# A change to a kernel

A Trainium2 kernel in raw Bass. Each change is traced through the code before it is run; then its result is given, and at the end why.

## The inputs

From the reference program:

~~~python
kernel_name = 'mk_vit_tower_cls_d1_tok_img1024_r4_cda388'
~~~

The reference program's inputs, by name, type and shape:

~~~text
x: float32 [32, 3, 96, 96]
cls_tok: float32 [1, 1, 256]
L0_tok_W: float32 [256, 768]
L0_tok_b: float32 [256]
L0_attn_Wq: float32 [256, 256]
L0_attn_Wk: float32 [256, 256]
L0_attn_Wv: float32 [256, 256]
L0_attn_Wo: float32 [256, 256]
L0_attn_bo: float32 [256]
L0_attn_betas: float32 [1, 4, 1, 1]
L0_attn_mem: float32 [4, 64, 64]
L0_attn_z: float32 [4, 64, 1]
L0_ffn_shared_w1: float32 [1024, 256]
L0_ffn_shared_w2: float32 [256, 1024]
L0_ffn_experts_w1: float32 [8, 1024, 256]
L0_ffn_experts_w2: float32 [8, 256, 1024]
L0_ffn_gate_w: float32 [8, 256]
~~~

## The kernel

This version passes the check below. Parts that the changes do not touch are left out, as marked.

~~~python
# ... lines 1 to 3 stand in the diff
ALU = mybir.AluOpType
ACT = mybir.ActivationFunctionType
F32 = mybir.dt.float32
F16 = mybir.dt.float16
U32 = mybir.dt.uint32
I32 = mybir.dt.int32
AX_X = mybir.AxisListType.X
P = 128
IMAGES, SEQ, D = 32, 37, 256
PER_TILE = 3
T = PER_TILE * SEQ
NT = -(-IMAGES // PER_TILE)
TOKENS = IMAGES * SEQ
LAST = TOKENS - (NT - 1) * T
HEADS, HD = 4, 64
KC = D // P
PATCH = 768
PC = PATCH // P
# ... lines 22 to 28 stand in the diff
CHUNK = 1024
CHUNKS = 4
EW = CHUNKS * 2 * CHUNK
# ... lines 32 to 37 stand in the diff
    with ExitStack() as ctx:
        def sb(name, shape, dt=F32):
            return ctx.enter_context(nc.sbuf_tensor(name, shape, dt))
        def sem(name):
            return ctx.enter_context(nc.semaphore(name))
# ... lines 43 to 49 stand in the diff
        top_at = sb("top_at", [P, NT, 8], U32)
        gates = sb("gates", [P, 2, NT])
        gate_gap = sb("gate_gap", [P, 2, NT])
        slot_gate = sb("slot_gate", [P, SLOT_TILES])
        gather_id = sb("gather_id", [P, SLOT_TILES], U32)
        add_id = sb("add_id", [P, SLOT_TILES], U32)
        expert_of = sb("expert_of", [P, SLOT_TILES], I32)
        slot_rows = sb("slot_rows", [P, 4, 2 * D], F16)
        x_t = sb("x_t", [P, 2, 4 * P], F16)
        act_out = sb("act_out", [P, 2, 512])
        hid_hi = sb("hid_hi", [P, 2, HIDDEN], F16)
        hid_lo = sb("hid_lo", [P, 2, HIDDEN], F16)
        y = sb("y", [P, 3, D])
        space = weights[:, EARLY * EW:].bitcast(F32)
        used = [0]
        def part(*dims):
# ... lines 66 to 73 left out
            if len(dims) == 3:
# ... lines 75 to 81 stand in the diff
        s_ob = part(D)
# ... lines 83 to 85 left out
        s_mem = part(KC, P)
# ... lines 87 to 93 stand in the diff
        xln_t = part(2, KC, T)
# ... lines 95 to 98 left out
        prob = part(2, HEADS * T)
        prob_t = part(2, HEADS * T)
# ... lines 101 to 112 stand in the diff
        newton = part(4)
# ... lines 114 to 130 left out
        s_dummy = sb("s_dummy", [P, 1])
        s_lower = sb("s_lower", [P, 8, 8])
# ... lines 133 to 139 stand in the diff
        tiles_cmp = temp[:, 448:528].rearrange("p (a b) -> p a b", b=10)
        tri = temp[:, 528:592].rearrange("p (a b) -> p a b", b=8)
# ... lines 142 to 149 left out
        attn_in = sem("attn_in")
# ... lines 151 to 157 stand in the diff
        embed_ready = sem("embed_ready")
# ... lines 159 to 167 left out
        xln_t_ready = sem("xln_t_ready")
        qk_ready = sem("qk_ready")
        v_ready = sem("v_ready")
        qk_copied = sem("qk_copied")
        v_copied = sem("v_copied")
# ... lines 173 to 182 left out
        dens_ready = sem("dens_ready")
# ... lines 184 to 187 left out
        h2_ready = sem("h2_ready")
        row_hi_ready = sem("row_hi_ready")
        row_lo_ready = sem("row_lo_ready")
        x2_turned = sem("x2_turned")
        x2_t_ready = sem("x2_t_ready")
        logits_ready = sem("logits_ready")
        gap_ready = sem("gap_ready")
        gap_exp = sem("gap_exp")
        top_done = sem("top_done")
# ... lines 197 to 208 left out
        experts_known = sem("experts_known")
        w_hi = sem("w_hi")
        w_lo = sem("w_lo")
        slot_rows_in = [sem(f"slot_rows_in{i}") for i in range(4)]
        x_turned = sem("x_turned")
        x_t_ready = sem("x_t_ready")
        hid_ready = sem("hid_ready")
        hid_acted = sem("hid_acted")
        hi_ready = sem("hi_ready")
        lo_ready = sem("lo_ready")
        y_ready = sem("y_ready")
        y_half = sem("y_half")
        y_scaled = sem("y_scaled")
        shared_out = [sem(f"shared_out{i}") for i in range(3)]
        added = sem("added")
# ... lines 224 to 239 stand in the diff
            if n >= len(LATE_COUNTS):
                return range(0)
            first = FRONT_CHUNKS + sum(LATE_COUNTS[:n])
            return range(first, first + LATE_COUNTS[n])
        def wait_split(eng, chunks):
            eng.wait_ge(w_lo, chunks)
        def pair_of(c, w):
            both = weights[:, bass.ds(2 * CHUNK * c, 2 * CHUNK)]
# ... lines 248 to 259 left out
        def _(sp):
# ... lines 261 to 290 left out
            for step in range(STEPS + 1):
# ... lines 292 to 297 left out
                if 0 <= t < NT:
                    m = T if t < NT - 1 else LAST
# ... lines 300 to 306 stand in the diff
        def _(pe):
            def scores(t):
                pe.wait_ge(qk_copied, t + 1)
# ... lines 310 to 324 left out
            def turn_prob(t):
                pe.wait_ge(prob_ready, t + 1)
                if t >= 1:
                    pe.wait_ge(prob_t_ready, t)
                for hd in range(HEADS):
                    mm = nc.tensor.transpose(bank[2][0:T, hd * T:(hd + 1) * T],
                                             prob[0:T, t % 2, hd * T:(hd + 1) * T], s_id[0:T, 0:T])
                mm.then_inc(prob_turned, 1)
            def turn_attn(t):
                pe.wait_ge(attn_ready, t + 1)
                if t >= 1:
                    pe.wait_ge(attn_t_ready, t)
                if t >= 2:
                    pe.wait_ge(x2_t_ready, t - 1)
                for k in range(KC):
                    mm = nc.tensor.transpose(bank[3][:, k * T:(k + 1) * T],
                                             attn[0:T, t % 2, k * P:(k + 1) * P], s_id[0:T, 0:T])
                mm.then_inc(attn_turned, 1)
# ... lines 343 to 354 left out
            def embed(t):
# ... lines 356 to 365 left out
                mm.then_inc(embed_ready, 1)
            def turn_rows(t):
                pe.wait_ge(row_lo_ready, t + 1)
                pe.wait_ge(attn_t_ready, min(t + 2, NT))
                if t >= 1:
# ... lines 371 to 377 stand in the diff
                if t >= 1:
                    pe.wait_ge(qk_copied, t)
# ... lines 380 to 392 left out
            def mix_values(t):
# ... lines 394 to 401 left out
                for k in range(KC):
                    nc.tensor.matmul(bank[7][0:T, D + k * P:D + (k + 1) * P], sq[:, t % 3, k],
                                     s_mem[:, k], start=True, stop=True)
                pe.wait_ge(xln_t_ready, min(t + 3, NT))
                for k in range(KC):
                    mm = nc.tensor.matmul(bank[1][0:T, 2 * k:2 * k + 2], sq[:, t % 3, k],
                                          s_z[:, k], start=True, stop=True)
                mm.then_inc(mixed_ready, 1)
            def project_out(t):
                pe.wait_ge(attn_t_ready, t + 1)
                pe.wait_ge(h_ready, min(t + 5, NT))
                if t >= 1:
                    pe.wait_ge(h2_ready, t)
                for k in range(KC):
                    mm = nc.tensor.matmul(bank[4][0:T, D:2 * D], attn_t[:, t % 2, k], s_wo[:, k],
                                          start=(k == 0), stop=(k == KC - 1))
                mm.then_inc(wo_ready, 1)
            def logits(t):
                pe.wait_ge(x2_t_ready, t + 1)
                if t == 0:
                    pe.wait_ge(gate_pair_ready, 1)
# ... lines 423 to 438 stand in the diff
                    turn_xln(s - 1)
# ... lines 440 to 449 left out
                if 0 <= s - 5 < NT:
                    turn_rows(s - 5)
                if 0 <= s - 3 < NT:
# ... lines 453 to 458 stand in the diff
                pe.wait_ge(ones_ready, 1)
# ... lines 460 to 467 left out
            def inverse():
                pe.wait_ge(tables_ready, 1)
                pe.wait_ge(tile_values_ready, 1)
                for a in range(2 * NT):
                    mm = nc.tensor.matmul(bank[7][:, 0:5 * SLOT_TILES], in_row[0:T, a],
# ... lines 473 to 485 stand in the diff
                        col = (4 * half_ + c) * P
                        for k in range(KC):
                            for w, x in ((0, 0), (0, 1), (1, 0)):
                                mm = nc.tensor.matmul(
                                    o, weights[:, bass.ds(base + 2 * k * CHUNK + 2 * (col - col % D)
                                                          + w * D + col % D, P)],
# ... lines 492 to 561 stand in the diff
            def exps(t):
# ... lines 563 to 583 left out
            def copy_attn_t(t):
# ... lines 585 to 587 left out
                nc.scalar.copy(attn_t[:, t % 2].rearrange("p a b -> p (a b)"),
# ... lines 589 to 597 stand in the diff
                act.wait_ge(qk_ready, t + 1)
                if t >= 2:
                    act.wait_ge(scores_ready, t - 1)
                nc.scalar.copy(qk_t[:, t % 2].rearrange("p a b -> p (a b)"),
                               bank[5][:, 0:4 * T]).then_inc(qk_copied, 1)
# ... lines 603 to 614 left out
            def norm1(t):
# ... lines 616 to 618 left out
                nc.scalar.activation(xln[0:T, t % 2], h[0:T, t % RING], ACT.Identity,
                                     scale=rstd[0:T, t % 2:t % 2 + 1],
                                     bias=shift[0:T, t % 2:t % 2 + 1]).then_inc(xln_ready, 1)
            def norm2(t):
# ... lines 623 to 630 stand in the diff
            def exp_gap(t):
# ... lines 632 to 637 stand in the diff
                    nc.scalar.activation(keep[0:T, HEADS:], s_beta[0:T], ACT.Exp,
                                         scale=-1.0).then_inc(beta_exp, 1)
# ... lines 640 to 645 stand in the diff
                    copy_attn_t(s - 4)
# ... lines 647 to 656 left out
                    norm2(s - 4)
# ... lines 658 to 683 stand in the diff
            for q in range(4):
                act.wait_ge(h2_stored[q], 16 * len(range(q, NT, 4)))
            def late_hi(n):
# ... lines 687 to 714 stand in the diff
            def link(ins):
                steps_done[0] += 1
                ins.then_inc(pool_step, 1)
                pool.wait_ge(pool_step, steps_done[0])
            def inv_std(t, src, done, slot, scale):
# ... lines 720 to 728 left out
                nc.gpsimd.tensor_scalar(shift[0:T, slot:slot + 1], y_, mv[0:T, slot, 0:1], -1.0,
                                        ALU.mult, ALU.mult).then_inc(done, 1)
            def q_terms(t):
                pool.wait_ge(q_tanh_ready, t + 1)
                if t >= 1:
                    pool.wait_ge(sq_ready, t)
# ... lines 735 to 740 stand in the diff
            for s in range(STEPS):
                if s < NT:
# ... lines 743 to 746 left out
                    if s >= RING:
                        pool.wait_ge(h2_ready, s - RING + 1)
                    nc.gpsimd.tensor_tensor(h_bo[0:T, s % RING], h[0:T, s % RING], s_ob[0:T],
                                            ALU.add).then_inc(h_bo_ready, 1)
                if 0 <= s - 1 < NT:
# ... lines 752 to 768 stand in the diff
                        for n, value in enumerate((s_tid[0:T], *(gate_parts[0:T, q, k] for q in range(3)))):
                            last = nc.gpsimd.tensor_tensor(
                                in_tile[0:T, at, n], in_tile[0:T, at, 4],
# ... lines 772 to 786 stand in the diff
            for j in range(SLOT_TILES):
                pool.wait_ge(y_scaled, NT + j + 1)
# ... lines 789 to 797 left out
        def _(dve):
            steps_done = [0]
            def link(ins):
                steps_done[0] += 1
                ins.then_inc(dve_step, 1)
                dve.wait_ge(dve_step, steps_done[0])
            def max_score(t):
                dve.wait_ge(scores_ready, t + 1)
                for odd in range(2):
                    last = nc.vector.tensor_reduce(
                        neg_max[0:T, t % 2, 2 * odd:2 * odd + 2],
                        bank[7 * odd][0:T, 0:2 * T].rearrange("p (a b) -> p a b", b=T), AX_X, ALU.max,
                        negate=True)
                last.then_inc(max_ready, 1)
# ... lines 812 to 853 left out
            def residual(t):
                dve.wait_ge(wo_ready, t + 1)
                dve.wait_ge(h_bo_ready, t + 1)
                if t >= 4:
                    dve.wait_ge(row_hi_ready, t - 3)
                    dve.wait_ge(h2_stored[t % 4], 16 * (t // 4))
                nc.vector.tensor_tensor(h2[0:T, t % 4], bank[4][0:T, D:2 * D], h_bo[0:T, t % RING],
                                        ALU.add).then_inc(h2_ready, 1)
                dve.wait_ge(h2_ready, t + 1)
# ... lines 863 to 869 stand in the diff
                dve.wait_ge(logits_ready, t + 1)
                link(nc.vector.tensor_scalar(logit[0:T], bank[6][0:T, D:D + EXPERTS],
                                             1.0 / (X_SCALE * W_SCALE), None, ALU.mult))
                link(nc.vector.max(top[0:T, t], logit[0:T]))
                nc.vector.max_index(top_at[0:T, t], top[0:T, t], logit[0:T]).then_inc(top_done, 1)
                nc.vector.tensor_tensor(gate_gap[0:T, 0, t:t + 1], top[0:T, t, 1:2], top[0:T, t, 0:1],
                                        ALU.subtract).then_inc(gap_ready, 1)
            def split_lo(c):
                dve.wait_ge(w_hi, c + 1)
# ... lines 879 to 886 stand in the diff
                    link(nc.vector.tensor_scalar(keep[0:T, 0:HEADS], keep[0:T, HEADS:], 1.0, None, ALU.add))
# ... lines 888 to 908 left out
                if 0 <= s - 1 < NT:
# ... lines 910 to 915 stand in the diff
            dve.wait_ge(top_done, NT)
# ... lines 917 to 922 left out
            link(nc.vector.memset(member[0:T, NT:NT + 1], 0.0))
# ... lines 924 to 934 stand in the diff
                link(nc.vector.tensor_tensor(
# ... lines 936 to 985 left out
            def fill_rows(k):
                at = slice(k * NT, (k + 1) * NT)
                last = nc.vector.tensor_tensor(
                    in_row[0:T, at], over(s_iota[0:T].rearrange("p (a b) -> p a b", a=1), NT, P),
                    over(slot_f[0:T, 2, at].rearrange("p (a b) -> p a b", b=1), NT, P), ALU.is_equal)
                if k:
                    last.then_inc(tables_ready, 1)
                else:
                    link(last)
            def slot_tables():
# ... lines 996 to 1000 left out
                nc.vector.scalar_tensor_tensor(out=add_id[:], in0=vacant[:], scalar=s_dummy[:, 0:1],
                                               in1=bank[7][:, 0:n], op0=ALU.mult,
                                               op1=ALU.add).then_inc(slots_known, 1)
                link(nc.vector.tensor_reduce(
# ... lines 1005 to 1079 stand in the diff
    import ml_dtypes
# ... lines 1081 to 1098 left out
        at = slice(HD * (hd % 2), HD * (hd % 2) + HD)
# ... lines 1100 to 1123 left out
        before=(tok[:, None] < tok[None, :]).astype(np.float16), valid=valid, token_id=token_id,
# ... lines 1125 to 1137 left out
~~~

## The check

Each version is built for the chip and then run in the instruction-level simulator with its race detector on. The run must end, and the outputs must be finite and agree with the reference within bounds. A version can fail by a data race, a semaphore race, a deadlock, NaN or inf, wrong values, a read of memory that it has not written, or a refusal by the build. The simulator fills memory that was never written with NaN and refuses most reads of bytes that still belong to an earlier tile.

## Change 1, to the kernel above

~~~diff
--- before.py
+++ after.py
@@ -1,3 +1,4 @@
+import functools
 from contextlib import ExitStack
 import concourse.bass as bass
 from concourse import mybir
@@ -22,7 +23,6 @@
 EXPERTS, HIDDEN = 8, 1024
 HC = HIDDEN // P
 SLOT_TILES = (2 * TOKENS + EXPERTS * (P - 1)) // P
-LOADED = 13
 EPS = 1e-5
 ROUND = 1.5 * 2.0 ** 23
 X_SCALE, W_SCALE, H_SCALE, G_SCALE = 64.0, 64.0, 16.0, 2.0 ** 14
@@ -32,6 +32,10 @@
 STAGES = 6
 EARLY = 4
 RING = 5
+ROWS = 4
+XS = T + 1
+BESIDE = 5
+FIRST = NT
 def build(nc, patches, w_embed, embed_bias, w_qk, w_v, w_o, out_bias, betas, mem, z, w_ffn, w_gate,
           ident, ident16, causal, before, valid, token_id, dummy_id, lower, iota, steps, out):
     x_rows = nc.dram_tensor("x_rows", [NT * T, 2 * D], F16, kind="Internal").ap()
@@ -43,7 +47,8 @@
         bank = [ctx.enter_context(nc.psum_tensor(f"bank{i}", [P, 512], F32)) for i in range(8)]
         weights = sb("weights", [P, (EXPERTS + 1) * EW], F16)
         stage = sb("stage", [P, STAGES, CHUNK])
-        rows = sb("rows", [P, NT, 2 * D], F16)
+        rows = sb("rows", [P, ROWS, 2 * D], F16)
+        x2_t = sb("x2_t", [P, NT, 4 * XS], F16)
         id16 = sb("id16", [P, P], F16)
         gate_pair = sb("gate_pair", [P, KC, 2, EXPERTS], F16)
         top = sb("top", [P, NT, 8])
@@ -75,7 +80,10 @@
                 return ap.rearrange("p (a b c) -> p a b c", b=dims[1], c=dims[2])
             return ap
         s_we = part(PC, D)
+        s_patch = part(2, PC, T)
         s_wqk = part(KC, 4, P)
+        assert used[0] <= EW // 2
+        used[0] = EW // 2
         s_wv = part(KC, D)
         s_wo = part(KC, D)
         s_eb = part(D)
@@ -87,7 +95,6 @@
         s_z = part(KC, 2)
         s_wg = part(KC, EXPERTS)
         keep = part(2 * HEADS)
-        s_patch = part(2, PC, T)
         h = part(RING, D)
         h_bo = part(RING, D)
         xln = part(2, D)
@@ -101,12 +108,11 @@
         neg_max = part(2, HEADS)
         mix = part(4, 2 * HEADS)
         share = part(2 * HEADS)
-        read = sb("read", [P, D])[:]
+        read = part(D)
         attn = part(2, D)
         attn_t = part(2, KC, T)
         xln2 = part(2, D)
         h2 = part(4, D)
-        x2_t = part(2, 4 * T // 2)
         stats = part(2, 6)
         mv = part(4, 2)
         rstd = part(4)
@@ -133,7 +139,7 @@
         s_iota = sb("s_iota", [P, P])
         s_steps = sb("s_steps", [P, 10])
         top_f = sb("top_f", [P, 2, NT])
-        temp = y[:].rearrange("p a b -> p (a b)")
+        temp = prob.rearrange("p a b -> p (a b)")
         rank = temp[:, 0:96].rearrange("p (a b) -> p a b", b=8)
         pick = temp[:, 96:272].rearrange("p (k a b) -> p k a b", k=2, b=8)
         prod = temp[:, 272:448].rearrange("p (k a b) -> p k a b", k=2, b=8)
@@ -151,7 +157,7 @@
         route_in = sem("route_in")
         patches_in = [sem(f"patches_in{i}") for i in range(2)]
         stage_in = [sem(f"stage_in{i}") for i in range(STAGES)]
-        rows_out = sem("rows_out")
+        rows_out = [sem(f"rows_out{i}") for i in range(ROWS)]
         h2_stored = [sem(f"h2_stored{i}") for i in range(4)]
         dummy_zero = sem("dummy_zero")
         dummy_out = sem("dummy_out")
@@ -224,16 +230,19 @@
         def staged(eng, c):
             eng.wait_ge(stage_in[c % STAGES], 16 * (c // STAGES + 1))
         NCHUNK = (EXPERTS + 1) * CHUNKS
-        FRONT_CHUNKS = EARLY * CHUNKS
         STEPS = NT + 5
+        STEP_CHUNKS = [0] + [2] * 5 + [1] * 10
+        EARLY_CHUNKS = EARLY * CHUNKS
+        FRONT_CHUNKS = sum(STEP_CHUNKS)
+        assert len(STEP_CHUNKS) == STEPS and sum(STEP_CHUNKS[:FIRST + 1]) == EARLY_CHUNKS
+        assert FRONT_CHUNKS == EARLY_CHUNKS + CHUNKS
         def chunks_at(step):
-            first, last = 1, STEPS - 1
-            if not first <= step < last:
+            if not 0 <= step < STEPS:
                 return range(0)
-            return range(FRONT_CHUNKS * (step - first) // (last - first),
-                         FRONT_CHUNKS * (step + 1 - first) // (last - first))
-        LATE_SHARED = [0] + [1] * 10
-        LATE_SLOT = [2, 2, 2, 2, 1, 1, 0]
+            first = sum(STEP_CHUNKS[:step])
+            return range(first, first + STEP_CHUNKS[step])
+        LATE_SHARED = [0] * 7 + [1] * 4
+        LATE_SLOT = [2, 2, 2, 2, 2, 2, 0]
         LATE_COUNTS = LATE_SHARED + LATE_SLOT
         assert FRONT_CHUNKS + sum(LATE_COUNTS) == NCHUNK
         def late_at(n):
@@ -300,7 +309,7 @@
                     sp.wait_ge(h2_ready, t + 1)
                     sp.dma_start(out[t * T:t * T + m], h2[0:m, t % 4]).then_inc(h2_stored[t % 4], 16)
                     sp.wait_ge(row_lo_ready, t + 1)
-                    sp.dma_start(x_rows[t * T:(t + 1) * T], rows[0:T, t]).then_inc(rows_out, 16)
+                    sp.dma_start(x_rows[t * T:(t + 1) * T], rows[0:T, t % ROWS]).then_inc(rows_out[t % ROWS], 16)
             for c in range(FRONT_CHUNKS, NCHUNK):
                 load_chunk(c)
         @block.tensor
@@ -371,7 +380,7 @@
                     pe.wait_ge(x2_t_ready, t)
                 for q in range(4):
                     mm = nc.tensor.transpose(bank[3][:].bitcast(F16)[:, q * 128:q * 128 + T],
-                                             rows[0:T, t, q * P:(q + 1) * P], id16[0:T, 0:T])
+                                             rows[0:T, t % ROWS, q * P:(q + 1) * P], id16[0:T, 0:T])
                 mm.then_inc(x2_turned, 1)
             def project(t):
                 pe.wait_ge(xln_t_ready, t + 1)
@@ -423,16 +432,47 @@
                 pe.wait_ge(v_copied, min(t + 5, NT))
                 if t >= 1:
                     pe.wait_ge(top_done, t)
-                turned = x2_t[:, t % 2].bitcast(F16)
                 prods = [(0, 0), (0, 1), (1, 0)]
                 for k in range(KC):
                     for n, (a, b) in enumerate(prods):
                         q = 2 * a + k
-                        mm = nc.tensor.matmul(bank[6][0:T, D:D + EXPERTS], turned[:, q * T:(q + 1) * T],
+                        mm = nc.tensor.matmul(bank[6][0:T, D:D + EXPERTS], x2_t[:, t, q * XS:q * XS + T],
                                               gate_pair[:, k, b], start=(k == 0 and n == 0),
                                               stop=(k == KC - 1 and n == 2))
                 mm.then_inc(logits_ready, 1)
-            for s in range(STEPS):
+            def shared_up(n, half_, to):
+                if n == 0 and half_ == 0:
+                    pe.wait_ge(qk_copied, NT)
+                    wait_split(pe, CHUNKS)
+                if 0 < n < BESIDE or half_:
+                    pe.wait_ge(hid_acted, 2 * n + half_)
+                pe.wait_ge(x2_t_ready, n + 1)
+                for c in range(4):
+                    col = (4 * half_ + c) * P
+                    for k in range(KC):
+                        for w, x in ((0, 0), (0, 1), (1, 0)):
+                            at = 2 * k * CHUNK + 2 * (col - col % D) + w * D + col % D
+                            mm = nc.tensor.matmul(
+                                bank[to][:, c * P:c * P + T], weights[:, at:at + P],
+                                x2_t[:, n, (2 * x + k) * XS:(2 * x + k) * XS + T],
+                                start=(k == 0 and w + x == 0), stop=(k == 1 and w == 1))
+                mm.then_inc(hid_ready, 1)
+            def shared_down(n, half_, to):
+                pe.wait_ge(lo_ready, 2 * n + half_ + 1)
+                if half_ == 0:
+                    pe.wait_ge(v_copied, NT)
+                    if n >= 1:
+                        pe.wait_ge(y_scaled, n if n <= BESIDE else n - 1)
+                for c in range(4 * half_, 4 * half_ + 4):
+                    at = 2 * KC * CHUNK + c * 2 * D
+                    for hid, w in ((hid_hi, 0), (hid_hi, 1), (hid_lo, 0)):
+                        mm = nc.tensor.matmul(bank[to][0:T, 0:D], hid[:, n % 2, c * P:c * P + T],
+                                              weights[:, at + w * D:at + (w + 1) * D],
+                                              start=(c == 0 and hid is hid_hi and w == 0),
+                                              stop=(c == HC - 1 and hid is hid_lo))
+                if half_:
+                    mm.then_inc(y_ready, 1)
+            for s in range(FIRST + 1):
                 if 0 <= s - 3 < NT:
                     turn_prob(s - 3)
                 if 0 <= s - 1 < NT:
@@ -453,6 +493,34 @@
                     mix_values(s - 3)
                 if 0 <= s - 5 < NT:
                     logits(s - 5)
+            shared_up(0, 0, 5)
+            turn_prob(FIRST - 2)
+            shared_up(0, 1, 5)
+            turn_attn(FIRST - 3)
+            scores(FIRST - 1)
+            shared_down(0, 0, 6)
+            project_out(FIRST - 3)
+            turn_rows(FIRST - 4)
+            shared_down(0, 1, 6)
+            logits(FIRST - 4)
+            mix_values(FIRST - 2)
+            shared_up(1, 0, 5)
+            for s in range(FIRST + 2, STEPS):
+                n = s - FIRST
+                if s - 3 < NT:
+                    turn_prob(s - 3)
+                shared_up(n - 1, 1, 5)
+                if s - 4 < NT:
+                    turn_attn(s - 4)
+                if s - 3 < NT:
+                    mix_values(s - 3)
+                shared_down(n - 1, 0, 6)
+                if s - 4 < NT:
+                    project_out(s - 4)
+                turn_rows(s - 5)
+                shared_down(n - 1, 1, 6)
+                logits(s - 5)
+                shared_up(n, 0, 5)
             def ranks():
                 pe.wait_ge(members_ready, 1)
                 pe.wait_ge(route_in, 7 * 16)
@@ -473,13 +541,13 @@
                                           in_tile[0:T, a].rearrange("p c b -> p (c b)"),
                                           start=(a == 0), stop=(a == 2 * NT - 1))
                 mm.then_inc(inverse_ready, 1)
-            def turn(n, b, src, m):
+            def turn(j, src):
                 for q in range(4):
-                    mm = nc.tensor.transpose(bank[4][:].bitcast(F16)[:, q * P:q * P + m],
-                                             src[0:m, q * P:(q + 1) * P], id16[0:m, 0:m])
+                    mm = nc.tensor.transpose(bank[4][:].bitcast(F16)[:, q * P:(q + 1) * P],
+                                             src[:, q * P:(q + 1) * P], id16[:])
                 mm.then_inc(x_turned, 1)
             def up(n, b, m, base):
-                pe.wait_ge(x_t_ready, n + 1)
+                pe.wait_ge(x_t_ready, n - NT + 1)
                 for half_ in range(2):
                     for c in range(4):
                         o = bank[2 * b + half_][:, c * P:c * P + m]
@@ -492,70 +560,61 @@
                                     x_t[:, b, (2 * x + k) * P:(2 * x + k) * P + m],
                                     start=(k == 0 and w + x == 0), stop=(k == 1 and w == 1))
                     mm.then_inc(hid_ready, 1)
-            def down(n, b, m, base):
+            def down(n, b, m, base, halfway=None):
                 for c in range(HC):
                     if c % 4 == 0:
                         pe.wait_ge(lo_ready, 2 * n + c // 4 + 1)
+                    if c == 4 and halfway:
+                        halfway()
                     at = base + 2 * KC * CHUNK + c * 2 * D
                     nc.tensor.matmul(bank[5 + b][0:m, :], hid_hi[:, b, c * P:c * P + m],
                                      weights[:, bass.ds(at, 2 * D)], start=(c == 0), stop=False)
                     mm = nc.tensor.matmul(bank[5 + b][0:m, 0:D], hid_lo[:, b, c * P:c * P + m],
                                           weights[:, bass.ds(at, D)], start=False, stop=(c == HC - 1))
                 mm.then_inc(y_ready, 1)
-            pe.wait_ge(h2_ready, NT)
-            turn(0, 0, rows[:, 0], T)
+            def both_up(n):
+                for half_ in range(2):
+                    shared_up(n, half_, 2 * (n % 2) + half_)
+            def both_down(n):
+                for half_ in range(2):
+                    shared_down(n, half_, 6 if n < BESIDE else 5 + n % 2)
+            shared_up(BESIDE - 1, 1, 5)
             pe.wait_ge(attn_ready, NT)
-            pe.wait_ge(x2_t_ready, NT)
-            wait_split(pe, CHUNKS)
-            up(0, 0, T, 0)
+            both_up(BESIDE)
             ranks()
-            turn(1, 1, rows[:, 1], T)
-            up(1, 1, T, 0)
-            turn(2, 0, rows[:, 2], T)
-            down(0, 0, T, 0)
-            def shared_pair(n):
-                for b in range(2):
-                    up(n + b, b, T, 0)
-                    turn(n + b + 1, 1 - b, rows[:, bass.ds(n + b + 1, 1)].rearrange("p a b -> p (a b)"), T)
-                    down(n + b - 1, 1 - b, T, 0)
-            with pe.Fori(1, 3) as i:
-                shared_pair(2 * i)
-            inverse()
-            with pe.Fori(3, (NT - 1) // 2) as i:
-                shared_pair(2 * i)
-            up(NT - 1, 0, T, 0)
-            def experts(first):
-                return nc.values_load_multi_w_load_instructions(
-                    expert_of[0:1, first:min(first + LOADED, SLOT_TILES)],
-                    engines=[mybir.EngineType.PE], min_val=EW, max_val=EXPERTS * EW,
+            both_down(BESIDE - 1)
+            for n in range(BESIDE + 1, NT - 1):
+                both_up(n)
+                if n == NT - 2:
+                    inverse()
+                both_down(n - 1)
+            both_up(NT - 1)
+            base_of = {}
+            def know(j):
+                base_of[j] = nc.values_load_multi_w_load_instructions(
+                    expert_of[0:1, j:j + 1], engines=[mybir.EngineType.PE], min_val=EW, max_val=EXPERTS * EW,
                     skip_runtime_bounds_check_because="an expert's number is clamped to 1..EXPERTS where "
-                                                      "expert_of is written")[1]
-            base_of = {}
-            def know(first):
-                for i, value in enumerate(experts(first)):
-                    base_of[first + i] = value
-            def rows_of(j, r, quad):
-                pe.wait_ge(slot_rows_in[r], 16 * (quad + 1))
-                turn(NT + j, (NT + r) % 2, slot_rows[:, r], P)
-            rows_of(0, 0, 0)
-            down(NT - 2, 1, T, 0)
+                                                      "expert_of is written")[1][0]
+            def rows_of(j):
+                pe.wait_ge(slot_rows_in[j % 4], 16 * (j // 4 + 1))
+                turn(j, slot_rows[:, j % 4])
+            rows_of(0)
+            both_down(NT - 2)
             pe.wait_ge(experts_known, 1)
             know(0)
+            know(1)
             wait_split(pe, 2 * CHUNKS)
             up(NT, NT % 2, P, base_of[0])
-            rows_of(1, 1, 0)
-            down(NT - 1, 0, T, 0)
-            def slot_step(j, r, quad_next):
+            rows_of(1)
+            both_down(NT - 1)
+            for j in range(1, SLOT_TILES):
                 if j < EXPERTS:
                     wait_split(pe, (j + 2) * CHUNKS)
-                up(NT + j, (NT + r) % 2, P, base_of[j])
-                if (j + 1) % LOADED == 0 and j + 1 < SLOT_TILES:
-                    know(j + 1)
-                if quad_next is not None:
-                    rows_of(j + 1, (r + 1) % 4, quad_next)
-                down(NT + j - 1, (NT + r + 1) % 2, P, base_of[j - 1])
-            for j in range(1, SLOT_TILES):
-                slot_step(j, j % 4, (j + 1) // 4 if j + 1 < SLOT_TILES else None)
+                up(NT + j, (NT + j) % 2, P, base_of[j])
+                if j + 1 < SLOT_TILES:
+                    rows_of(j + 1)
+                down(NT + j - 1, (NT + j - 1) % 2, P, base_of[j - 1],
+                     functools.partial(know, j + 1) if j + 1 < SLOT_TILES else None)
             down(NT + SLOT_TILES - 1, (NT + SLOT_TILES - 1) % 2, P, base_of[SLOT_TILES - 1])
         @block.scalar
         def _(act):
@@ -589,9 +648,7 @@
                                bank[3][:, 0:KC * T]).then_inc(attn_t_ready, 1)
             def copy_x2_t(t):
                 act.wait_ge(x2_turned, t + 1)
-                if t >= 2:
-                    act.wait_ge(logits_ready, t - 1)
-                nc.scalar.copy(x2_t[:, t % 2].bitcast(F16).rearrange("p (a b) -> p a b", b=T),
+                nc.scalar.copy(x2_t[:, t].rearrange("p (a b) -> p a b", b=XS)[:, :, 0:T],
                                bank[3][:].bitcast(F16)[:, 0:512].rearrange("p (a b) -> p a b", b=128)[:, :, 0:T]
                                ).then_inc(x2_t_ready, 1)
             def copy_qkv(t):
@@ -623,8 +680,11 @@
                 act.wait_ge(rstd2, t + 1)
                 if t >= 2:
                     act.wait_ge(row_lo_ready, t - 1)
+                if t >= ROWS:
+                    act.wait_ge(x2_turned, t - ROWS + 1)
+                    act.wait_ge(rows_out[t % ROWS], 16 * (t // ROWS))
                 at = slice(2 + t % 2, 3 + t % 2)
-                for dst in (xln2[0:T, t % 2], rows[0:T, t, 0:D]):
+                for dst in (xln2[0:T, t % 2], rows[0:T, t % ROWS, 0:D]):
                     last = nc.scalar.activation(dst, h2[0:T, t % 4], ACT.Identity, scale=rstd[0:T, at],
                                                 bias=shift[0:T, at])
                 last.then_inc(row_hi_ready, 1)
@@ -632,6 +692,17 @@
                 act.wait_ge(gap_ready, t + 1)
                 nc.scalar.activation(gate_gap[0:T, 1, t:t + 1], gate_gap[0:T, 0, t:t + 1],
                                      ACT.Exp).then_inc(gap_exp, 1)
+            def silu(n, half_, m, src):
+                act.wait_ge(hid_ready, 2 * n + half_ + 1)
+                if n >= 1:
+                    act.wait_ge(lo_ready, 2 * n + half_ - 1)
+                d_ = act_out[:, half_].rearrange("p (a b) -> p a b", b=P)[:, :, 0:m]
+                s_ = bank[src][:].rearrange("p (a b) -> p a b", b=P)[:, :, 0:m]
+                nc.scalar.activation(d_, s_, ACT.Silu,
+                                     scale=1.0 / (X_SCALE * W_SCALE)).then_inc(hid_acted, 1)
+            def both_silu(n, m):
+                for half_ in range(2):
+                    silu(n, half_, m, 2 * (n % 2) + half_)
             for s in range(STEPS):
                 if s == 2:
                     act.wait_ge(attn_in, 7 * 16)
@@ -640,6 +711,8 @@
                     nc.scalar.mul(gate_pair[:, :, 0], s_wg, W_SCALE).then_inc(gate_hi, 1)
                 if 0 <= s - 3 < NT:
                     copy_prob_t(s - 3)
+                if s > FIRST:
+                    silu(s - FIRST - 1, 1, T, 5)
                 if 0 <= s - 1 < NT:
                     copy_xln_t(s - 1)
                 if 0 <= s - 4 < NT:
@@ -658,26 +731,13 @@
                 if 0 <= s - 5 < NT:
                     exp_gap(s - 5)
                 for c in chunks_at(s):
+                    if c == EARLY_CHUNKS:
+                        act.wait_ge(embed_ready, NT)
+                        act.wait_ge(qk_ready, NT)
                     split_hi(c)
-            def copy_x_t(n, b, m, first=False):
-                act.wait_ge(x_turned, n + 1)
-                if not first:
-                    act.wait_ge(hid_ready, 2 * n - 2)
-                v_ = bank[4][:].bitcast(F16)[:, 0:4 * P].rearrange("p (a b) -> p a b", b=P)
-                d_ = x_t[:, b].rearrange("p (a b) -> p a b", b=P)
-                nc.scalar.copy(d_[:, :, 0:m], v_[:, :, 0:m]).then_inc(x_t_ready, 1)
-            def silu(n, b, m, first=False):
-                for half_ in range(2):
-                    act.wait_ge(hid_ready, 2 * n + half_ + 1)
-                    if not first:
-                        act.wait_ge(lo_ready, 2 * n + half_ - 1)
-                    d_ = act_out[:, half_].rearrange("p (a b) -> p a b", b=P)[:, :, 0:m]
-                    s_ = bank[2 * b + half_][:].rearrange("p (a b) -> p a b", b=P)[:, :, 0:m]
-                    nc.scalar.activation(d_, s_, ACT.Silu,
-                                         scale=1.0 / (X_SCALE * W_SCALE)).then_inc(hid_acted, 1)
-            copy_x_t(0, 0, T, first=True)
-            silu(0, 0, T, first=True)
-            copy_x_t(1, 1, T, first=True)
+                if s >= FIRST:
+                    silu(s - FIRST, 0, T, 5)
+            silu(BESIDE - 1, 1, T, 5)
             act.wait_ge(wo_ready, NT)
             act.wait_ge(logits_ready, NT)
             act.wait_ge(row_lo_ready, NT)
@@ -687,28 +747,27 @@
                 for c in late_at(n):
                     if c == EXPERTS * CHUNKS:
                         act.wait_ge(inverse_ready, 1)
+                    if c == FRONT_CHUNKS:
+                        act.wait_ge(experts_known, 1)
                     split_hi(c)
-            for t in range(1, NT - 1):
-                silu(t, t % 2, T)
-                copy_x_t(t + 1, (t + 1) % 2, T)
-                late_hi(t)
-            silu(NT - 1, 0, T)
-            copy_x_t(NT, 1, P)
-            late_hi(NT - 1)
+            def copy_x_t(j):
+                act.wait_ge(x_turned, j + 1)
+                if j >= 2:
+                    act.wait_ge(hid_ready, 2 * (NT + j) - 2)
+                nc.scalar.copy(x_t[:, (NT + j) % 2], bank[4][:].bitcast(F16)[:, 0:4 * P]).then_inc(x_t_ready, 1)
+            for n in range(BESIDE, NT):
+                both_silu(n, T)
+                if n == NT - 1:
+                    copy_x_t(0)
+                late_hi(n)
             for j in range(len(LATE_SLOT) + len(LATE_SLOT) % 2):
-                silu(NT + j, (NT + j) % 2, P)
-                copy_x_t(NT + j + 1, (NT + j + 1) % 2, P)
+                both_silu(NT + j, P)
+                copy_x_t(j + 1)
                 late_hi(NT + j)
-            with act.Fori(len(LATE_SLOT) // 2 + len(LATE_SLOT) % 2, (SLOT_TILES - 2) // 2) as i:
-                for r in range(2):
-                    n = 2 * i + r + NT
-                    silu(n, (NT + r) % 2, P)
-                    copy_x_t(n + 1, (NT + r + 1) % 2, P)
-            n = NT + (SLOT_TILES - 2) // 2 * 2
-            for n in range(n, NT + SLOT_TILES):
-                silu(n, n % 2, P)
-                if n + 1 < NT + SLOT_TILES:
-                    copy_x_t(n + 1, (n + 1) % 2, P)
+            for j in range(len(LATE_SLOT) + len(LATE_SLOT) % 2, SLOT_TILES):
+                both_silu(NT + j, P)
+                if j + 1 < SLOT_TILES:
+                    copy_x_t(j + 1)
         @block.gpsimd
         def _(pool):
             steps_done = [0]
@@ -735,6 +794,12 @@
                 nc.gpsimd.tensor_scalar(q_num, q_min[:, t % 2], 1.0, 1.0, ALU.mult, ALU.add)
                 nc.gpsimd.tensor_scalar(q_den, q_min[:, t % 2], -1.0, 1.0, ALU.mult,
                                         ALU.add).then_inc(q_terms_ready, 1)
+            def add_shared(t):
+                m = T if t < NT - 1 else LAST
+                pool.wait_ge(h2_stored[t % 4], 16 * (t // 4 + 1))
+                pool.wait_ge(y_scaled, t + 1)
+                pool.dma_start(out[t * T:t * T + m], y[0:m, t % 3],
+                               accum_op=ALU.add).then_inc(shared_out[t % 3], 16)
             link(nc.gpsimd.memset(half[:], -0.5))
             nc.gpsimd.memset(y[:, 2], 0.0).then_inc(dummy_zero, 1)
             nc.gpsimd.memset(ones[:], 1.0).then_inc(ones_ready, 1)
@@ -752,17 +817,17 @@
                     q_terms(s - 1)
                 if 0 <= s - 4 < NT:
                     inv_std(s - 4, stats2, rstd2, 2 + s % 2, X_SCALE)
+                if s > FIRST:
+                    add_shared(s - FIRST - 1)
             def gather(j):
                 if j >= 4:
-                    pool.wait_ge(x_turned, NT + j - 3)
+                    pool.wait_ge(x_turned, j - 3)
                 nc.gpsimd.indirect_dma_start(
                     out=slot_rows[:, j % 4], out_offset=None, in_=x_rows,
                     in_offset=bass.IndirectOffsetOnAxis(ap=gather_id[:, j:j + 1], axis=0)
                 ).then_inc(slot_rows_in[j % 4], 16)
-            for q in range(4):
-                pool.wait_ge(h2_stored[q], 16 * len(range(q, NT, 4)))
-            for t in range(NT):
-                if t == 2:
+            for t in range(BESIDE - 1, NT):
+                if t == BESIDE + 1:
                     pool.wait_ge(tile_hots_ready, 1)
                     for k in range(2):
                         at = slice(k * NT, (k + 1) * NT)
@@ -772,15 +837,13 @@
                                 value.rearrange("p (a b) -> p a b", b=1).broadcast_to([T, NT, SLOT_TILES]),
                                 ALU.mult)
                     last.then_inc(tile_values_ready, 1)
-                if t == 7:
+                if t == NT - 3:
                     pool.wait_ge(slots_known, 1)
-                    pool.wait_ge(rows_out, 16 * NT)
+                    for q in range(ROWS):
+                        pool.wait_ge(rows_out[q], 16 * len(range(q, NT, ROWS)))
                     for j in range(4):
                         gather(j)
-                m = T if t < NT - 1 else LAST
-                pool.wait_ge(y_scaled, t + 1)
-                pool.dma_start(out[t * T:t * T + m], y[0:m, t % 3],
-                               accum_op=ALU.add).then_inc(shared_out[t % 3], 16)
+                add_shared(t)
             for q in range(3):
                 pool.wait_ge(shared_out[q], 16 * len(range(q, NT, 3)))
             pool.wait_ge(dummy_out, 16)
@@ -863,7 +926,7 @@
                 layer_stats(h2[0:T, t % 4], 2 + t % 2, stats2)
             def row_lo(t):
                 dve.wait_ge(row_hi_ready, t + 1)
-                nc.vector.tensor_tensor(rows[0:T, t, D:2 * D], xln2[0:T, t % 2], rows[0:T, t, 0:D],
+                nc.vector.tensor_tensor(rows[0:T, t % ROWS, D:2 * D], xln2[0:T, t % 2], rows[0:T, t % ROWS, 0:D],
                                         ALU.subtract).then_inc(row_lo_ready, 1)
             logit = sb("logit", [P, 8])
             def top2(t):
@@ -879,8 +942,30 @@
                 nc.vector.scalar_tensor_tensor(out=lo_of(c), in0=staged_of(c), scalar=W_SCALE,
                                                in1=hi_of(c), op0=ALU.mult,
                                                op1=ALU.subtract).then_inc(w_lo, 1)
+            def split_half(n, half_, m):
+                dve.wait_ge(hid_acted, 2 * n + half_ + 1)
+                if n >= 2 and half_ == 0:
+                    dve.wait_ge(y_ready, n - 1)
+                src = act_out[:, half_].rearrange("p (a b) -> p a b", b=P)[:, :, 0:m]
+                def four(ap):
+                    return ap[:, n % 2, half_ * 512:half_ * 512 + 512].rearrange(
+                        "p (a b) -> p a b", b=P)[:, :, 0:m]
+                nc.vector.tensor_scalar(four(hid_hi), src, H_SCALE, None, ALU.mult).then_inc(hi_ready, 1)
+                dve.wait_ge(hi_ready, 2 * n + half_ + 1)
+                nc.vector.scalar_tensor_tensor(out=four(hid_lo), in0=src, scalar=H_SCALE,
+                                               in1=four(hid_hi), op0=ALU.mult,
+                                               op1=ALU.subtract).then_inc(lo_ready, 1)
+            def split_hidden(n, m):
+                for half_ in range(2):
+                    split_half(n, half_, m)
+            def shared_y(t):
+                dve.wait_ge(y_ready, t + 1)
+                if t >= 3:
+                    dve.wait_ge(shared_out[t % 3], 16 * (t // 3))
+                nc.vector.tensor_scalar(y[0:T, t % 3], bank[6 if t < BESIDE else 5 + t % 2][0:T, 0:D],
+                                        1.0 / (H_SCALE * W_SCALE), None, ALU.mult).then_inc(y_scaled, 1)
             dve.wait_ge(consts_in, 5 * 16)
-            for s in range(STEPS):
+            for s in range(FIRST + 1):
                 if s == 3:
                     dve.wait_ge(attn_in, 7 * 16)
                     dve.wait_ge(beta_exp, 1)
@@ -910,6 +995,27 @@
                     finish_sq(s - 1)
                 if 0 <= s - 4 < NT:
                     row_lo(s - 4)
+            dve.wait_ge(dummy_out, 16)
+            for s in range(FIRST + 1, STEPS):
+                n = s - FIRST
+                split_half(n - 1, 0, T)
+                if s - 2 < NT:
+                    max_score(s - 2)
+                for c in chunks_at(s - 1):
+                    split_lo(c)
+                split_half(n - 1, 1, T)
+                if s > FIRST + 1 and s - 3 < NT:
+                    combine(s - 3)
+                if s - 4 < NT:
+                    residual(s - 4)
+                shared_y(n - 1)
+                top2(s - 5)
+                if s == FIRST + 1:
+                    combine(s - 3)
+                if s - 4 < NT:
+                    row_lo(s - 4)
+            for c in chunks_at(STEPS - 1):
+                split_lo(c)
             def over(ap, *dims):
                 return ap.broadcast_to([T, *dims])
             dve.wait_ge(route_in, 7 * 16)
@@ -924,11 +1030,12 @@
             nc.vector.tensor_tensor(member[0:T, 0:NT], prod[0:T, 0],
                                     over(s_valid[0:T].rearrange("p (a b) -> p a b", b=1), NT, 8),
                                     ALU.mult).then_inc(members_ready, 1)
-            def find_slots():
+            def gate_values():
                 dve.wait_ge(gap_exp, NT)
                 link(nc.vector.tensor_scalar(gates[0:T, 1], gate_gap[0:T, 1], 1.0, None, ALU.add))
                 link(nc.vector.reciprocal(gates[0:T, 0], gates[0:T, 1]))
                 link(nc.vector.tensor_tensor(gates[0:T, 1], gates[0:T, 0], gate_gap[0:T, 1], ALU.mult))
+            def find_slots():
                 dve.wait_ge(ranks_ready, 1)
                 link(nc.vector.tensor_copy(rank[0:T], bank[7][0:T, 0:(NT + 1) * 8].rearrange(
                     "p (a b) -> p a b", b=8)))
@@ -1005,75 +1112,51 @@
                     gate_sum[:], bank[7][:, n:4 * n].rearrange("p (a b) -> p b a", b=n), AX_X, ALU.add))
                 link(nc.vector.tensor_scalar(slot_gate[:], gate_sum[:],
                                              1.0 / (G_SCALE * H_SCALE * W_SCALE), None, ALU.mult))
-            def split_hidden(n, b, m, first=False):
-                for half_ in range(2):
-                    dve.wait_ge(hid_acted, 2 * n + half_ + 1)
-                    if not first and half_ == 0:
-                        dve.wait_ge(y_ready, n - 1)
-                    src = act_out[:, half_].rearrange("p (a b) -> p a b", b=P)[:, :, 0:m]
-                    def four(ap):
-                        return ap[:, b, half_ * 512:half_ * 512 + 512].rearrange(
-                            "p (a b) -> p a b", b=P)[:, :, 0:m]
-                    nc.vector.tensor_scalar(four(hid_hi), src, H_SCALE, None, ALU.mult).then_inc(hi_ready, 1)
-                    dve.wait_ge(hi_ready, 2 * n + half_ + 1)
-                    nc.vector.scalar_tensor_tensor(out=four(hid_lo), in0=src, scalar=H_SCALE,
-                                                   in1=four(hid_hi), op0=ALU.mult,
-                                                   op1=ALU.subtract).then_inc(lo_ready, 1)
-            def output(n, b, m, dst, scale):
-                dve.wait_ge(y_ready, n + 1)
-                nc.vector.tensor_scalar(dst, bank[5 + b][0:m, 0:D], scale, None,
-                                        ALU.mult).then_inc(y_half, 1)
-                dve.wait_ge(y_half, n + 1)
-                nc.vector.scalar_tensor_tensor(out=dst, in0=bank[5 + b][0:m, D:2 * D], scalar=scale,
-                                               in1=dst, op0=ALU.mult, op1=ALU.add).then_inc(y_scaled, 1)
-            def shared_y(t):
-                if t >= 3:
-                    dve.wait_ge(shared_out[t % 3], 16 * (t // 3))
-                output(t, t % 2, T, y[0:T, t % 3], 1.0 / (H_SCALE * W_SCALE))
             def late_lo(n):
                 for c in late_at(n):
                     split_lo(c)
-            split_hidden(0, 0, T, first=True)
-            dve.wait_ge(dummy_out, 16)
+            split_hidden(BESIDE - 1, T)
+            gate_values()
+            split_hidden(BESIDE, T)
             find_slots()
-            for t in range(1, NT):
-                split_hidden(t, t % 2, T, first=(t == 1))
+            shared_y(BESIDE - 1)
+            for t in range(BESIDE + 1, NT):
+                split_hidden(t, T)
+                if t == NT - 2:
+                    slot_tables()
                 shared_y(t - 1)
-                if t == 2:
+                if t == BESIDE + 1:
                     fill_tiles()
-                if t in (3, 4):
-                    fill_rows(t - 3)
-                if t == 5:
-                    slot_tables()
+                if t in (BESIDE + 2, BESIDE + 3):
+                    fill_rows(t - BESIDE - 2)
                 late_lo(t)
-            def slot_y(j, b):
-                output(NT + j, b, P, y[:, b], slot_gate[:, bass.ds(j, 1)])
-            split_hidden(NT, NT % 2, P)
+            def slot_y(j):
+                b = (NT + j) % 2
+                dst, scale = y[:, b], slot_gate[:, j:j + 1]
+                dve.wait_ge(y_ready, NT + j + 1)
+                nc.vector.tensor_scalar(dst, bank[5 + b][:, 0:D], scale, None,
+                                        ALU.mult).then_inc(y_half, 1)
+                dve.wait_ge(y_half, j + 1)
+                nc.vector.scalar_tensor_tensor(out=dst, in0=bank[5 + b][:, D:2 * D], scalar=scale,
+                                               in1=dst, op0=ALU.mult, op1=ALU.add).then_inc(y_scaled, 1)
+            split_hidden(NT, P)
             shared_y(NT - 1)
             late_lo(NT)
-            split_hidden(NT + 1, (NT + 1) % 2, P)
+            split_hidden(NT + 1, P)
             late_lo(NT + 1)
             for q in range(3):
                 dve.wait_ge(shared_out[q], 16 * len(range(q, NT, 3)))
-            slot_y(0, NT % 2)
-            split_hidden(NT + 2, NT % 2, P)
-            slot_y(1, (NT + 1) % 2)
+            slot_y(0)
+            split_hidden(NT + 2, P)
+            slot_y(1)
             late_lo(NT + 2)
-            def slot_step(j, r):
-                split_hidden(NT + j, (NT + r) % 2, P)
+            for j in range(3, SLOT_TILES):
+                split_hidden(NT + j, P)
                 dve.wait_ge(added, 16 * (j - 2))
-                slot_y(j - 1, (NT + r + 1) % 2)
-            for j in range(3, 7):
-                slot_step(j, j % 4)
+                slot_y(j - 1)
                 late_lo(NT + j)
-            SLOT_LOOP = (SLOT_TILES - 3) // 4
-            with dve.Fori(1, SLOT_LOOP) as i:
-                for r in range(3, 7):
-                    slot_step(4 * i + r, r % 4)
-            for j in range(4 * SLOT_LOOP + 3, SLOT_TILES):
-                slot_step(j, j % 4)
             dve.wait_ge(added, 16 * (SLOT_TILES - 2))
-            slot_y(SLOT_TILES - 1, (NT + SLOT_TILES - 1) % 2)
+            slot_y(SLOT_TILES - 1)
 def kernel(x, cls_tok, L0_tok_W, L0_tok_b, L0_attn_Wq, L0_attn_Wk, L0_attn_Wv, L0_attn_Wo, L0_attn_bo,
            L0_attn_betas, L0_attn_mem, L0_attn_z, L0_ffn_shared_w1, L0_ffn_shared_w2,
            L0_ffn_experts_w1, L0_ffn_experts_w2, L0_ffn_gate_w):
~~~

### Trace

1. The diff, in order.
- Constants: `ROWS = 4`, `XS = 112`, `BESIDE = 5`, `FIRST = 11`; `LOADED` goes.
- `rows` shrinks to 4 slots; `x2_t` becomes an SBUF tensor with one slot per tile; `read` and `s_patch` move inside `space`; `temp` moves from `y` to `prob`.
- `rows_out` becomes four semaphores; `STEP_CHUNKS`, `LATE_SHARED` and `LATE_SLOT` are redrawn.
- PE: `shared_up` (bank 5, later 0 to 3) and `shared_down` (bank 6, later 5/6) run among the last front steps; `logits` reads the new `x2_t`; `turn`, `up` and `down` change, and the `pe.Fori` loops over `shared_pair` are unrolled.
- ACT: `silu` per half, `norm2` waits on `rows_out`, new waits in `split_hi`, `copy_x_t(j)`.
- Pool: `add_shared` from step 12, gathers at tile 8.
- DVE: `split_half`, `shared_y`, a second front loop, `gate_values`, unrolled slots.

2. Space. `rows` goes from 11264 to 4096 bytes a partition, `x2_t` adds 11·448·2 = 9856, and `read` removes 1024: net +1664. The full total cannot be formed. Inside `space`, the first group is 1536 + 1332 + 1024 = 3892 floats, at most 4096, so the assert holds.

3. Chunk counts. `STEP_CHUNKS` has 1+5+10 = 16 entries, summing to 20; steps 0 to 11 give 16 = `EARLY_CHUNKS`. The late lists give 4 + 12 = 16, and 20 + 16 = 36 = `NCHUNK`. The asserts hold.

4. Does chunk 16 overwrite `s_we`, `s_patch` or `s_wqk` while PE reads them? Chunks 16 to 19 cover floats 0 to 4095. ACT waits `embed_ready, NT` and `qk_ready, NT` before chunk 16, and DVE's `split_lo` waits `w_hi`. Closed. Chunk 20 first waits `experts_known`, and the earlier `logits_ready`, `wo_ready` and `attn_ready` uses have passed; the increment of `experts_known` is left out.

5. `rows` ring: at t = 4 `norm2` waits `x2_turned` 1 and `rows_out[0]` 16, so PE's and the store's reads of slot 0 are finished. At t = 10 it waits `x2_turned` 7 and `rows_out[2]` 32. `h2_stored[t % 4]` in `add_shared(0)` is 16: `residual(4)` waits for that value before the next store can exist, so increments of two stores never mix.

6. PE order after s = 11: `shared_up(0,0)`, `turn_prob(9)`, `shared_up(0,1)`, `turn_attn(8)`, `scores(10)`, `shared_down(0,0)`, `project_out(8)`, `turn_rows(7)`, `shared_down(0,1)`, `logits(7)`, `mix_values(9)`, `shared_up(1,0)`. For s = 13 to 15 the tile indices of `turn_prob`, `turn_attn`, `mix_values`, `project_out`, `turn_rows` and `logits` run on to 10. No tile is missed.

7. Do the engines block each other there? `shared_up(0,1)` needs `hid_acted` 1, given by `silu(0,0)` at the end of ACT step 11. DVE at s = 12 does `split_half(0,0)`, `max_score(10)`, chunk 15, `split_half(0,1)`, `residual(8)`, `shared_y(0)`, `top2(7)`, `combine(9)`, `row_lo(8)`. `combine(9)` follows `top2(7)`, as PE puts `mix_values(9)` after `logits(7)`. At s = 13 `turn_attn(9)` needs `combine(9)`, which is behind it, and `combine(10)` needs `mix_values(10)`, which precedes `shared_down(1,0)`. The printed lines form no cycle.

8. Bank 5: `shared_up(0,0)` waits `qk_copied, NT`; half 1 waits `hid_acted` 1; `shared_up(1,0)` waits 2; middle `shared_up(3,1)` waits 7. At n = 5 half 0 goes to bank 2 and half 1 to bank 3; `attn_ready, NT` and `logits(10)`'s `x2_t_ready` 11 come before. For n = 7, bank 2 again, PE has already waited `hid_acted` 13 in `shared_up(6,1)`. Closed.

9. Hidden buffers. `silu(n, half_)` waits `lo_ready` 2n + half_ − 1, which is `split_half(n−1, half_)`. `split_half(2,0)` waits `y_ready` 1 before overwriting slot 0 of `hid_hi`. Both closed.

10. Bank 6 has two tenants in steps 12 to 15: `bank[to][0:T, 0:D]` from `shared_down(…, 6)` and `bank[6][0:T, D:D + EXPERTS]` from `logits`. Between the halves of `shared_down(0)` PE writes only banks 4 and 3, so the accumulation group is not broken.

11. Is `shared_down(1,0)` ordered after `top2(7)`'s read of bank 6? It waits `lo_ready` 3, incremented by `split_half(1,0)`, which follows `top2(7)` on DVE, whose read of bank 6 is closed by `link`. Ordered.

12. Is `logits` ordered with `shared_y`'s read of bank 6? `shared_down(0,1)` ends with `mm.then_inc(y_ready, 1)`. DVE then passes `dve.wait_ge(y_ready, t + 1)` and reads `bank[6 …][0:T, 0:D]`. PE goes directly to `logits(7)`, whose waits are `x2_t_ready` 8, `v_copied` 11 and `top_done` 7. `x2_t_ready` 8 follows from `turn_rows(7)`, issued before `shared_down(0,1)`; `v_copied` was already met; `top_done` 7 is `top2(6)` in step 11. None follows `shared_y(0)`, whose own signal is `y_scaled` 1. PE first waits for that in `shared_down(1,0)`, after `logits(7)`.

13. The bytes differ (columns 0 to 255 against 256 to 263), but bank and partitions 0 to 110 are the same. The Trainium skill's PSUM page says a TensorE write and a VectorE read in one bank and quadrant collide even at disjoint columns, and must be guarded by bank. The kernel's own `v_copied` wait in `logits` gives bank 6 such a guard against an ACT reader. The same opening recurs with `logits(8)` to `logits(10)` against `shared_y(1)` to `shared_y(3)`.

14. Slot phase: `turn(1)` into bank 4 follows `up(NT)`, which waited `x_t_ready` 1; `copy_x_t(2)` waits `hid_ready` 24, the end of `up(NT)`; `y_half` now counts slots only and its wait is j + 1. `shared_down(5)` waits `y_scaled` 5, `shared_down(6)` waits 5 for bank 5. These close.

15. Weighing: counts, rings and queue order hold on the printed lines. The opening left is bank 6, where `logits(7)` writes with nothing placing it after `shared_y(0)`'s read, both released by the end of the same matmul group. Values would probably be right if the check tracked bytes only. With banks counted, the forecast is a PSUM conflict reported as a data race near step 12.

Verdict before the run: it fails with a data race (chance of passing: 35 in 100).

### Result

The version failed with a data race.

~~~text
PsumBankConflict: PSUM bank conflict (core 0): DVE READ(bank6) and the earlier PE WRITE(bank6) both use PSUM bank 6, partitions 0-31, and nothing orders them: the earlier instruction is PE instruction #564 and engine DVE is only synchronized with PE instructions through #558.
Prior Instruction I-1064 :  PE Matmult out=[dt.float32@bank6_set+256:[[512, 111], [1, 8]]] in=[dt.float16@gate_pair_set+16:[[32, 128], [1, 8]], dt.float16@x2_t_set+3472:[[4928, 128], [1, 111]]] start_tensor_calc=False stop_tensor_calc=True tile_size=(128, 128) tile_position=(0, 0)  update:S[logits_ready]++1
Current Instruction I-12070 : DVE TensorScalarPtr wait:S[y_ready]>=1 out=[dt.float32@y_set:[[768, 111], [1, 256]]] in=[dt.float32@bank6_set:[[512, 111], [1, 256]], 0.0009765625] op0=AluOpType.mult reverse0=False op1=AluOpType.bypass reverse1=False apply_transpose=False is_tensor_scalar_addr=False is_scalar_tensor_tensor=False is_tensor_tensor_scan=False negate_second_output=False  update:S[y_scaled]++1
~~~

## Trying a fix

Step 12 found this fault: DVE's `TensorScalarPtr`, released by `y_ready` 1, is `shared_y(0)`, and PE instruction #564 is the last matmul of `logits(7)` (`x2_t` offset 3472 = 7·448 + 3·112). A wait on `y_scaled` in `logits` must order tiles 7 to 10.

~~~diff
--- before.py
+++ after.py
@@ -433,4 +433,6 @@
                 if t >= 1:
                     pe.wait_ge(top_done, t)
+                if t >= FIRST - 4:
+                    pe.wait_ge(y_scaled, t - FIRST + 5)
                 prods = [(0, 0), (0, 1), (1, 0)]
                 for k in range(KC):
~~~

Tiles 7 to 10 now wait for `y_scaled` 1 to 4, so each bank 6 write follows the matching `shared_y` read. DVE runs `shared_y(n - 1)` before `top2(s - 5)`, and its `y_ready` comes from the preceding `shared_down`, so no cycle arises on the printed lines. The remaining risk is a later fault that this one hid: the chunks written over `space`, the `experts_known` increment, which is left out, or the unrolled slots. Chance of passing: 77 in 100.

The patched version passed the check.

By the printed waits, and borne out by the run, `y_scaled` 1 to 4 orders `logits(7)` to `logits(10)` after `shared_y(0)` to `shared_y(3)`; the patched version was not run on a chip. It cures the fault. It gives up the overlap of those reads with those matmuls and with what stands behind them in PE's order, such as `mix_values(9)` and `shared_up(1, 0, 5)`. The single run does not prove each tile's wait separately.

## Why change 1 failed

The rule is in the message and the Trainium skill's PSUM page: a TensorE write and a VectorE read in one bank and quadrant must be ordered, even at disjoint columns. Before the change PE issued every `logits` before the first `down`, so no result read could meet one. If the two overlap on a chip, which nothing prevents, the page reports `PSUM_COLLISION` and mostly wrong data for the reader (not run here).

The trace in hindsight. Steps 12 and 13 decided it, and both hold. Step 1 misplaces one thing: ACT's new waits stand before the calls of `split_hi`, not in it. The result settles the doubt in step 15: banks are counted, even for disjoint columns. The message names only the pair for tile 7; the recurrence that step 13 gives for `logits(8)` to `logits(10)` follows from the printed order but was not run alone, and the patched version covers those tiles too. Step 4 left the increment of `experts_known` open, as it stands in left-out lines; the patched version ended and passed, so no deadlock or race came of it in that run. Step 15's remark that values would probably be right under a byte-only check is a guess, not run.

To carry over. When a change interleaves two phases that share a PSUM bank, check that every two accesses to it by different engines among TensorE, VectorE and ScalarE are ordered, by bank and quadrant, even if the columns are disjoint. A TensorE write issued after the completion increment that releases a read is one such pair.
